# A change to a kernel

A Trainium2 kernel in raw Bass. Each change is traced through the code before it is run; then its result is given, and at the end why.

## The inputs

From the reference program:

~~~python
kernel_name = 'mk_adj_resnorm_d4_adj_256_e5f05c'
~~~

The reference program's inputs, by name, type and shape:

~~~text
x: float32 [128, 64, 256]
adj: float32 [64, 64]
L0_gnn_W1: float32 [256, 128]
L0_gnn_b1: float32 [128]
L0_gnn_W2: float32 [128, 256]
L0_gnn_b2: float32 [256]
L1_gnn_W1: float32 [512, 256]
L1_gnn_b1: float32 [512]
L1_gnn_g1: float32 [512]
L1_gnn_be1: float32 [512]
L1_gnn_W2: float32 [256, 512]
L1_gnn_b2: float32 [256]
L1_gnn_g2: float32 [256]
L1_gnn_be2: float32 [256]
L2_gnn_W_lin: float32 [256, 256]
L2_gnn_W_val: float32 [256, 256]
L2_gnn_a: float32 [4, 64]
L2_gnn_W_out: float32 [256, 256]
L2_gnn_src: int32 [512]
L2_gnn_dst: int32 [512]
L3_gnn_Wg0: float32 [256, 256]
L3_gnn_bg0: float32 [256]
L3_gnn_Wg1: float32 [256, 256]
L3_gnn_bg1: float32 [256]
L3_gnn_Wih: float32 [4, 1024, 256]
L3_gnn_Whh: float32 [4, 1024, 256]
L3_gnn_bih: float32 [4, 1024]
L3_gnn_bhh: float32 [4, 1024]
~~~

## The kernel

This version passes the check below. Parts that the changes do not touch are left out, as marked.

~~~python
from contextlib import ExitStack, contextmanager
import concourse.bass as bass
# ... lines 3 to 8 stand in the diff
AX = mybir.AxisListType.X
P = 128
N = 64
D = 256
# ... lines 13 to 15 left out
TIE = 2.0 ** -30
BIG = 1e30
ROOT2 = 2.0 ** 0.5
class Chain:
    def __init__(self, eng, sem, entries):
        self.eng, self.sem, self.entries, self.n, self.turns = eng, sem, entries, 0, 0
    def go(self, ins):
        ins.then_inc(self.sem, 1)
        self.n += 1
    def link(self, ins):
        self.go(ins)
        self.eng.wait_ge(self.sem, self.turns + self.n)
    @contextmanager
    def loop(self, count, per_turn, start=0):
        at, outer = self.n, self.turns
        self.eng.sem_inc(self.entries, 1)
        with self.eng.Fori(start, start + count) as i:
            self.turns = outer + (i - start) * per_turn
            yield i
            assert self.n - at == per_turn, (self.n - at, per_turn)
        self.n, self.turns = at + count * per_turn, outer
# ... lines 37 to 44 left out
def constant_tables():
# ... lines 46 to 48 left out
    parts = dict(eye=p == c, not_eye=p != c, below=p > c + 1, first=p == c + 1, from_first=p > c, tie=(c - p) * TIE, sub=c == p - 1, sup=c == p + 1)
# ... lines 50 to 53 left out
    return np.concatenate([parts[k].astype(np.float32) for k in TABLES], 1)
class Mem:
    def __init__(self, nc, ctx):
        self.nc, self.ctx = nc, ctx
        self.ps = ctx.enter_context(nc.psum_tensor("ps", [P, 8 * 512], F32))
    def sb(self, name, shape, dt=F32):
        return self.ctx.enter_context(self.nc.sbuf_tensor(name, shape, dt))
    def sem(self, name):
        return self.ctx.enter_context(self.nc.semaphore(name))
def scope(nc, ctx):
    held = []
    def sb(name, shape, dt=F32):
        return ctx.enter_context(nc.sbuf_tensor(name, shape, dt))
    def sem(name):
        held.append(ctx.enter_context(nc.semaphore(name)))
        return held[-1]
    def clear():
        with nc.Block() as block:
            @block.gpsimd
            def _(pool):
                for s in held:
                    pool.sem_clear(s)
    sem.clear = clear
    return sb, sem
def spectral_basis(nc, m, io):
    with ExitStack() as ctx:
        sb, sem = scope(nc, ctx)
        at, width = table_slices()
        tab = sb("tab", [N, width])
        T = {k: tab[:, a:b] for k, (a, b) in at.items()}
# ... lines 84 to 87 left out
        low = sb("low", [N, 2 * N])
        col = sb("col", [N, 64])
# ... lines 90 to 113 left out
        with nc.Block() as block:
            @block.sync
            def _(sp):
                sp.dma_start(tab[:, :], io["tables"]).then_inc(tables_in, 16)
                sp.dma_start(adj2[:, 0, :], io["adj"]).then_inc(adj_in, 16)
                sp.dma_start(adj2[:, 1, :], io["adj_t"]).then_inc(adj_in, 16)
                sp.wait_ge(tables_in, 16)
                sp.wait_ge(adj_in, 32)
                load_weights(m, io, sp)
                sp.wait_ge(bd_zero, 1)
                for h in range(2):
                    sp.dma_start(m.bd_adj[h * N:(h + 1) * N, h * N:(h + 1) * N], io["adj_t"]).then_inc(bd_adj_in, 16)
                sp.wait_ge(bd_adj_in, 32)
            @block.gpsimd
            def _(pool):
                pool.memset(m.bd_adj[:, :], 0.0).then_inc(bd_zero, 1)
                pool.wait_ge(tables_in, 16)
                pool.wait_ge(adj_in, 32)
                load_rows(m, io, pool)
                pool.memset(m.bd_u[:, :], 0.0).then_inc(bd_zero, 1)
                pool.memset(m.bd_ut[:, :], 0.0).then_inc(bd_zero, 1)
                pool.memset(m.bd_hat[:, :], 0.0).then_inc(bd_zero, 1)
            @block.scalar
            def _(act):
                act.wait_ge(sqrt_in, 1)
                act.activation(c(4, 2), c(2, 2), ACT.Sqrt).then_inc(sqrt_out, 1)
                with act.Fori(0, reflectors) as k:
                    act.wait_ge(square_out, k + 1)
                    act.activation(c(7), ps[0:N, 1536:1537], ACT.Sqrt).then_inc(sqrt_out, 1)
                with act.Fori(0, LEVELS) as l:
                    act.wait_ge(sq2_in, l * 2 + 1)
                    act.activation(c(59), c(58), ACT.Sqrt).then_inc(sq2_out, 1)
                    act.wait_ge(sq2_in, l * 2 + 2)
                    act.activation(c(59), c(58), ACT.Sqrt).then_inc(sq2_out, 1)
# ... lines 148 to 419 left out
G = 4
GROUPS = 16
TILES = G * GROUPS
ROWS = TILES * P
GR = G * P
# ... lines 425 to 443 left out
def layer_norm(nc, m, tag, out=None):
    with ExitStack() as ctx:
        sb, sem = scope(nc, ctx)
        var, root, inv, corr, shift = (sb(f"{tag}_{k}", [P, TILES]) for k in ("var", "root", "inv", "corr", "shift"))
        step, turns = sem(f"{tag}_step"), sem(f"{tag}_turns")
        var_in, root_out, scales_out = sem(f"{tag}_var_in"), sem(f"{tag}_root_out"), sem(f"{tag}_scales_out")
        even_done, odd_done, stored = sem(f"{tag}_even_done"), sem(f"{tag}_odd_done"), sem(f"{tag}_stored")
        with nc.Block() as block:
            @block.vector
            def _(dve):
                link = Chain(dve, step, turns).link
                nc.vector.tensor_scalar(var[:, :], m.mv[:, :, 1], EPS, None, ALU.add).then_inc(var_in, 1)
                dve.wait_ge(root_out, 1)
                inverse_root(nc, link, inv[:, :], root[:, :], var[:, :], corr[:, :])
                nc.vector.scalar_tensor_tensor(shift[:, :], m.mv[:, :, 0], -1.0, inv[:, :], ALU.mult, ALU.mult)\
                    .then_inc(scales_out, 1)
                with dve.Fori(0, TILES // 2) as i:
                    x = m.X[:, bass.ds(i * 2, 1), :]
                    nc.vector.tensor_scalar(x, x, m.mv[:, bass.ds(i * 2, 1), 0], inv[:, bass.ds(i * 2, 1)],
                                            ALU.subtract, ALU.mult).then_inc(even_done, 1)
            @block.scalar
            def _(act):
                act.wait_ge(var_in, 1)
                nc.scalar.activation(root[:, :], var[:, :], ACT.Sqrt).then_inc(root_out, 1)
                act.wait_ge(scales_out, 1)
                with act.Fori(0, TILES // 2) as i:
                    x = m.X[:, bass.ds(i * 2 + 1, 1), :]
                    nc.scalar.activation(x, x, ACT.Identity, bias=shift[:, bass.ds(i * 2 + 1, 1)],
                                         scale=inv[:, bass.ds(i * 2 + 1, 1)]).then_inc(odd_done, 1)
            if out is not None:
                @block.sync
                def _(sp):
                    view = out.rearrange("(t p) d -> p t d", p=P)
                    with sp.Fori(0, TILES // 8) as i:
                        sp.wait_ge(even_done, i * 4 + 4)
                        sp.wait_ge(odd_done, i * 4 + 4)
                        sp.dma_start(view[:, bass.ds(i * 8, 8), :], m.X[:, bass.ds(i * 8, 8), :]).then_inc(stored, 16)
                    sp.wait_ge(stored, 16 * (TILES // 8))
        sem.clear()
def load_rows(m, io, pool):
    rows = io["x"].rearrange("(t p) d -> p t d", p=P)
    for q in range(4):
        pool.dma_start(m.X[:, q * 16:(q + 1) * 16, :], rows[:, q * 16:(q + 1) * 16, :]).then_inc(m.x_in, 16)
# ... lines 487 to 492 stand in the diff
    mix_a = m.bd_u if first else m.bd_adj
    w1, w2 = (w["l0_w1"], w["l0_w2"]) if first else (w["l3_w0"], w["l3_w1"])
    b2 = w["l0_b2"] if first else w["l3_b1"]
    A_PS, B_PS, C_PS, D_PS = (ps[:, k * 1024:(k + 1) * 1024] for k in range(4))
    def chunked(bank):
        return bank.rearrange("p (c r) -> p c r", c=2)
    with ExitStack() as ctx:
        sb, sem = scope(nc, ctx)
# ... lines 501 to 508 left out
        xs_in, a_out, agg_in, b_out, pre_in, hid_in, c_out, mid_in, d_out, d_used = (
            sem(f"{tag}_{k}") for k in ("xs_in", "a_out", "agg_in", "b_out", "pre_in", "hid_in", "c_out", "mid_in",
                                        "d_out", "d_used"))
        ones_in, sums_out, sums_in = sem(f"{tag}_ones_in"), sem(f"{tag}_sums_out"), sem(f"{tag}_sums_in")
        step, turns = sem(f"{tag}_step"), sem(f"{tag}_turns")
        with nc.Block() as block:
            @block.gpsimd
            def _(pool):
                pool.wait_ge(m.x_in, 64)
                pool.tensor_copy(xs[:, :, :], m.X[:, 0:G, :]).then_inc(xs_in, 1)
                with pool.Fori(1, GROUPS) as i:
                    pool.wait_ge(a_out, i)
                    pool.tensor_copy(xs[:, :, :], m.X[:, bass.ds(i * G, G), :]).then_inc(xs_in, 1)
            @block.tensor
            def _(pe):
# ... lines 524 to 572 left out
            def _(act):
# ... lines 574 to 601 left out
            def _(dve):
                ch = Chain(dve, step, turns)
                if first:
                    dve.sem_inc(d_used, 1)
# ... lines 606 to 611 left out
                def bias_1(i):
                    dve.wait_ge(b_out, i + 1)
                    for h in range(2):
                        ins = nc.vector.scalar_tensor_tensor(
# ... lines 616 to 618 left out
                    ins.then_inc(pre_in, 1)
                def bias_2(i):
                    dve.wait_ge(c_out, i + 1)
                    nc.vector.tensor_tensor(mid[:, :, :], C_PS.rearrange("p (t d) -> p t d", t=G),
                                            b2[:, None, :].broadcast_to([P, G, D]), ALU.add).then_inc(mid_in, 1)
# ... lines 624 to 632 left out
                with ch.loop(GROUPS - 1, 2 * G + 1 if first else 0, start=1) as i:
                    bias_2(i - 1)
                    if first:
                        residual(i - 1)
                    else:
                        bias_1(i)
                bias_2(GROUPS - 1)
# ... lines 640 to 646 stand in the diff
    B_PS = ps[:, 1024:1024 + HC * GR]
    O_PS = [ps[:, 0:1024], ps[:, 1024:2048]]
    with ExitStack() as ctx:
        sb, sem = scope(nc, ctx)
        xs = sb("l1_xs", [P, G, D])
        hid = sb("l1_hid", [P, HC, GR])
        nrm = [sb(f"l1_nrm{s}", [P, 2, GR]) for s in range(2)]
        hstat = sb("l1_hstat", [P, HC, GROUPS, 6])
        ostat = sb("l1_ostat", [P, 2, GROUPS, 6])
        stat = sb("l1_stat", [P, G, 8])
        moments = sb("l1_moments", [P, HC + 2, 2])
        var, root, inv, corr, scale, mean, shift = (sb(f"l1_{k}", [P, HC + 2]) for k in
                                                    ("var", "root", "inv", "corr", "scale", "mean", "shift"))
        xs_in, a_out, agg_in, b_out, stats_in = (sem(f"l1_{k}") for k in ("xs_in", "a_out", "agg_in", "b_out",
                                                                          "stats_in"))
        b2_out, hid_in, c_out, out_in = (sem(f"l1_{k}") for k in ("b2_out", "hid_in", "c_out", "out_in"))
        nrm_in, turned, added = (sem(f"l1_{k}") for k in ("nrm_in", "turned", "added"))
# ... lines 664 to 669 stand in the diff
                pool.tensor_copy(xs[:, :, :], m.X[:, 0:G, :]).then_inc(xs_in, 1)
# ... lines 671 to 676 stand in the diff
                    pe.wait_ge(xs_in, i + 1)
                    for c in range(2):
                        for t in range(G):
                            mm = pe.matmul(A_PS[:, c * GR + t * P:c * GR + (t + 1) * P],
                                           xs[:, t, c * P:(c + 1) * P], m.bd_hat[:, :], start=True, stop=True)
                    mm.then_inc(a_out, 1)
                def hidden(i, done):
                    for h in range(HC):
                        if done is b_out:
                            pe.wait_ge(stats_in, i * HC + h + 1)
# ... lines 687 to 695 left out
                pe.wait_ge(agg_in, GROUPS)
                hidden(GROUPS - 1, b_out)
                def output(i):
                    for k in range(HC):
                        if k == 0:
                            pe.wait_ge(out_in, i + 1)
                        for h in range(2):
                            pe.wait_ge(hid_in, i * HC + k + 1)
# ... lines 704 to 706 left out
                pe.wait_ge(stats_in, GROUPS * HC + HC)
# ... lines 708 to 713 left out
                with pe.Fori(0, GROUPS // 2) as i:
                    for s in range(2):
# ... lines 716 to 721 left out
                        mm.then_inc(turned, 1)
            @block.scalar
            def _(act):
# ... lines 725 to 729 left out
                nc.scalar.activation(root[:, 0:HC], var[:, 0:HC], ACT.Sqrt).then_inc(root_out, 1)
                act.wait_ge(scales_in, 1)
                with act.Fori(0, GROUPS) as i:
                    for h in range(HC):
                        act.wait_ge(b2_out, i * HC + h + 1)
                        nc.scalar.activation(hid[:, h, :], B_PS[:, h * GR:(h + 1) * GR], ACT.Relu,
                                             bias=shift[:, h:h + 1], scale=scale[:, h:h + 1]).then_inc(hid_in, 1)
                act.wait_ge(var_in, 2)
                nc.scalar.activation(root[:, HC:], var[:, HC:], ACT.Sqrt).then_inc(root_out, 1)
                act.wait_ge(scales_in, 2)
                def norm_out(i, s):
                    for c in range(2):
                        ins = nc.scalar.activation(nrm[s][:, c, :], T[:, c, bass.ds(i * GR, GR)], ACT.Identity,
                                                   bias=shift[:, HC + c:HC + c + 1], scale=scale[:, HC + c:HC + c + 1])
                    ins.then_inc(nrm_in, 1)
                norm_out(0, 0)
                norm_out(1, 1)
                with act.Fori(1, GROUPS // 2) as i:
                    for s in range(2):
                        act.wait_ge(turned, i * 2 + s - 1)
                        norm_out(i * 2 + s, s)
            @block.vector
            def _(dve):
                ch = Chain(dve, step, turns)
                link = ch.link
# ... lines 755 to 766 stand in the diff
                        link(nc.vector.bn_aggr(moments[:, h, :], stats[:, h - a, :, :]))
                    q = slice(a, b)
                    ts(var[:, q], moments[:, q, 1], EPS, None, ALU.add).then_inc(var_in, 1)
                    dve.wait_ge(root_out, 1 if a == 0 else 2)
                    inverse_root(nc, link, inv[:, q], root[:, q], var[:, q], corr[:, q])
                    link(tt(scale[:, q], inv[:, q], w["l1_g"][:, q], ALU.mult))
                    link(tt(mean[:, q], moments[:, q, 0], w["l1_b"][:, q], ALU.add))
# ... lines 774 to 780 stand in the diff
                    dve.sem_inc(turns, 1)
                    for h in range(2):
                        nc.vector.bn_stats(ostat[:, h, bass.ds(i, 1), :], C_PS[:, h * GR:(h + 1) * GR])\
                            .then_inc(ostat_in, 1)
                    nc.vector.tensor_copy(T[:, :, bass.ds(i * GR, GR)], C_PS.rearrange("p (c r) -> p c r", c=2))\
                        .then_inc(out_in, 1)
                dve.wait_ge(ostat_in, GROUPS * 2)
                scales(HC, HC + 2, ostat)
                dve.sem_inc(added, 2)
                with ch.loop(GROUPS // 2, 2 * (2 * G + 1)) as i:
                    for s in range(2):
                        dve.wait_ge(turned, i * 2 + s + 1)
                        x = m.X[:, bass.ds(i * (2 * G) + s * G, G), :]
                        tt(x, O_PS[s].rearrange("p (t d) -> p t d", t=G), x, ALU.add).then_inc(added, 1)
                        dve.wait_ge(added, i * 2 + s + 3)
# ... lines 796 to 798 left out
EDGES = 512
# ... lines 800 to 804 left out
def graph_attention(nc, m, io):
    ps, w = m.ps, m.weights
    def bank(k, n=1):
        return ps[:, k * 512:(k + n) * 512]
    with ExitStack() as ctx:
        sb, sem = scope(nc, ctx)
# ... lines 811 to 813 left out
        rows = sb("rows", [P, 2, EDGES])
# ... lines 815 to 838 left out
        xs_in, turned, xt_in, q_out, v_out, xq_in, v_in, ws_in, gather_out, sum_in, leaky_in, score_out = (
# ... lines 840 to 844 left out
        staged, y_out, yt_in, o_out, added = (sem(f"l2_{k}") for k in ("staged", "y_out", "yt_in", "o_out", "added"))
        w_kept = sem("l2_w_kept")
        step, turns, pe_turns, pool_turns = (sem(f"l2_{k}") for k in ("step", "turns", "pe_turns", "pool_turns"))
        with nc.Block() as block:
            @block.sync
            def _(sp):
                sp.dma_start(ends_i[:, :, :], io["edge_ends"]).then_inc(edges_in, 16)
                sp.dma_start(rows_i[:, :, :], io["edge_rows"]).then_inc(edges_in, 16)
                sp.dma_start(log_a[:, :], io["adj_row"].broadcast_to([P, N * N])).then_inc(adj_in, 16)
            @block.gpsimd
            def _(pool):
                with pool.Fori(0, BLOCKS) as q:
                    with pool.Fori(0, BT) as t:
                        pool.wait_ge(turned, q * BT + t + 1)
                        pool.tensor_copy(xs[:, :], m.X[:, bass.ds(q * BT + t, 1), :]).then_inc(xs_in, 1)
                    pool.wait_ge(w_kept, (q + 1) * CHUNKS + 2)
                    pool.sem_inc(pool_turns, 1)
                    with pool.Fori(0, BT // 2) as i:
                        for s in range(2):
                            pool.wait_ge(y_out, q * BT + i * 2 + s + 1)
                            pool.tensor_copy(vs[s], value[:, bass.ds(i * 2 + s, 1), :]).then_inc(staged, 1)
            @block.tensor
            def _(pe):
# ... lines 868 to 975 left out
            def _(act):
# ... lines 977 to 984 left out
                with act.Fori(0, BLOCKS) as q:
# ... lines 986 to 1020 left out
                    def stage_weights(t, s):
                        act.wait_ge(y_out, q * BT + t + 1)
                        for b in range(2):
                            nc.scalar.activation(ws[s][:, :, b, :], attn[:, bass.ds(t, 1), :, :], ACT.Copy,
                                                 scale=of_batch[:, b:b + 1]).then_inc(ws_in, 1)
# ... lines 1026 to 1041 left out
            def _(dve):
                ch = Chain(dve, step, turns)
# ... lines 1044 to 1083 left out
                with ch.loop(BLOCKS, EC + 4 + CHUNKS * (soften + finish) + BT * (tile_steps + query_steps)) as q:
# ... lines 1085 to 1107 left out
                    def less_maximum(k):
# ... lines 1109 to 1119 left out
                        tt(x, x, top[:, :, None].broadcast_to([P, NODES, N]), ALU.subtract).then_inc(less_max, 1)
# ... lines 1121 to 1134 left out
                    with ch.loop(BT // 2, 2 * tile_steps) as i:
                        for s in range(2):
# ... lines 1137 to 1139 left out
                            tt(x, bank(2 * s + 1)[:, None, 0:D], x, ALU.add).then_inc(added, 1)
                            dve.wait_ge(added, u + 3)
# ... lines 1142 to 1145 left out
def window_batches(p):
    nb = P
    while nb * (N // p) > 512 or P % nb:
        nb -= 1
    return nb
def skip_lstms(nc, m, io):
# ... lines 1152 to 1171 stand in the diff
            return nb, nw, nb * nw, P // nb
        units, gates, groups = [0], [0], [0]
        for p in range(1, SKIPS + 1):
            n = shape(p)[3]
# ... lines 1176 to 1186 left out
        with nc.Block() as block:
            @block.sync
            def _(sp):
                sp.dma_start(bias2[:, 0, :], io["l3_bih"]).then_inc(bias_in, 16)
                sp.dma_start(bias2[:, 1, :], io["l3_bhh"]).then_inc(bias_in, 16)
# ... lines 1192 to 1203 stand in the diff
                    nb, nw, C, n = shape(p)
                    pe.wait_ge(wx_in, 16 * p)
# ... lines 1206 to 1221 stand in the diff
                                pe.wait_ge(wh_in, 16 * (p - 1))
                            if t:
                                pe.wait_ge(state_in, units[p - 1] + i * (2 * p) + 2 * t)
                                for q in order:
# ... lines 1226 to 1233 stand in the diff
            @block.scalar
            def _(act):
                act.sem_inc(gates_free, 2)
                act.wait_ge(bias_sum, 1)
                for p in range(1, SKIPS + 1):
                    nb, nw, C, n = shape(p)
                    with act.Fori(0, n) as i:
                        for t, c, order, u, g in each_unit(p):
                            unit = units[p - 1] + i * (2 * p) + u
                            act.wait_ge(state_in_primed, unit + 1)
                            for j, q in enumerate(order):
                                act.wait_ge(gates_out, gates[p - 1] + i * (8 * p - 2) + g + j + 1)
# ... lines 1246 to 1252 stand in the diff
                            act.wait_ge(cell_in, unit + 1)
                            nc.scalar.activation(tanh_c[c][:, 0:C], cell[:, c, 0:C], ACT.Tanh).then_inc(tanh_in, 1)
            @block.vector
            def _(dve):
# ... lines 1257 to 1267 stand in the diff
                            dve.wait_ge(gates_in, at + 2)
                            if t == 0:
                                tt(cell[:, c, 0:C], gi, gg, ALU.mult).then_inc(cell_in, 1)
                            else:
                                tt(gi, gi, gg, ALU.mult).then_inc(step, 1)
                                dve.wait_ge(gates_in, at + 3)
                                tt(gf, gf, cell[:, c, 0:C], ALU.mult).then_inc(step, 1)
                                ch.n += 2
                                dve.wait_ge(step, ch.turns + ch.n)
                                tt(cell[:, c, 0:C], gi, gf, ALU.add).then_inc(cell_in, 1)
# ... lines 1278 to 1284 stand in the diff
            def _(pool):
                pool.sem_inc(kept, 1)
                for p in range(1, SKIPS + 1):
                    nb, nw, C, n = shape(p)
# ... lines 1289 to 1298 stand in the diff
def turn_and_add(nc, m):
    ps, T = m.ps, m.T
    O_PS = [ps[:, 0:1024], ps[:, 1024:2048]]
    with ExitStack() as ctx:
# ... lines 1303 to 1326 stand in the diff
                                mm = pe.transpose(O_PS[s][:, t * D + c * P:t * D + (c + 1) * P],
                                                  fixed[s][:, c, t * P:(t + 1) * P], m.weights["eye"])
                        mm.then_inc(turned, 1)
            @block.vector
            def _(dve):
                ch = Chain(dve, step, turns)
                dve.sem_inc(added, 2)
                with ch.loop(GROUPS // 2, 2 * (2 * G + 1)) as i:
# ... lines 1335 to 1341 stand in the diff
        sem.clear()
def program(nc, io, out):
    with ExitStack() as ctx:
        m = Mem(nc, ctx)
        m.bd_u, m.bd_ut, m.bd_hat, m.bd_adj = (m.sb(k, [P, P]) for k in ("bd_u", "bd_ut", "bd_hat", "bd_adj"))
# ... lines 1347 to 1352 stand in the diff
        m.weights_in, m.x_in = m.sem("weights_in"), m.sem("x_in")
        m.weights_total = 16 * len(m.weights)
        spectral_basis(nc, m, io)
        two_products(nc, m, "l0", True)
# ... lines 1357 to 1363 stand in the diff
        with ExitStack() as inner:
            m.T = inner.enter_context(nc.sbuf_tensor("T3", [P, 2, ROWS], F32))
            two_products(nc, m, "l3", False)
            skip_lstms(nc, m, io)
            turn_and_add(nc, m)
        layer_norm(nc, m, "n3", out)
WEIGHTS = dict(l0_w1=[2, P], l0_w2=[1, D], l0_b1=[1], l0_b2=[D], eye=[P],
# ... lines 1371 to 1373 left out
def kernel(**inputs):
# ... lines 1375 to 1378 left out
    def chunks(w):
        return w.reshape(-1, P, w.shape[-1]).transpose(1, 0, 2)
# ... lines 1381 to 1384 left out
    head_vectors = np.zeros((P, 2, P), np.float32)
    for h in range(HEADS):
        head_vectors[h % 2 * N:(h % 2 + 1) * N, h // 2, h % 2] = a["L2_gnn_a"][h]
    given = dict(
        adj=a["adj"], adj_t=a["adj"].T, tables=constant_tables(), x=a["x"].reshape(ROWS, D),
        l0_w1=chunks(a["L0_gnn_W1"]), l0_w2=chunks(a["L0_gnn_W2"]), l0_b1=column(a["L0_gnn_b1"]),
        l0_b2=everywhere(a["L0_gnn_b2"]), eye=np.eye(P, dtype=np.float32),
# ... lines 1392 to 1399 stand in the diff
        l2_node=np.stack([np.where(np.arange(P) // N == b, np.arange(P) % N, -1) for b in range(2)], 1)
        .astype(np.float32),
        edge_ends=np.stack([a[k].reshape(EC, P).T for k in ("L2_gnn_src", "L2_gnn_dst")], 1),
        edge_rows=everywhere(np.stack([a["L2_gnn_src"], a["L2_gnn_dst"]])),
        l1_b=column(np.concatenate([a["L1_gnn_b1"], a["L1_gnn_b2"]])),
        l1_g=column(np.concatenate([a["L1_gnn_g1"], a["L1_gnn_g2"]])),
        l1_be=column(np.concatenate([a["L1_gnn_be1"], a["L1_gnn_be2"]])),
    )
    nc = bacc.Bacc("TRN2", target_bir_lowering=False, num_devices=1)
    io, arrays = {}, {}
    for name, v in given.items():
        v = np.ascontiguousarray(v)
# ... lines 1412 to 1417 stand in the diff
~~~

## The check

Each version is built for the chip and then run in the instruction-level simulator with its race detector on. The run must end, and the outputs must be finite and agree with the reference within bounds. A version can fail by a data race, a semaphore race, a deadlock, NaN or inf, wrong values, a read of memory that it has not written, or a refusal by the build. The simulator fills memory that was never written with NaN and refuses most reads of bytes that still belong to an earlier tile.

## Change 1, to the kernel above

~~~diff
--- before.py
+++ after.py
@@ -3,6 +3,7 @@
 from concourse import mybir
 F32 = mybir.dt.float32
 BF16 = mybir.dt.bfloat16
+F16 = mybir.dt.float16
 I32 = mybir.dt.int32
 ALU = mybir.AluOpType
 ACT = mybir.ActivationFunctionType
@@ -487,6 +488,74 @@
 def load_weights(m, io, sp):
     for k, v in m.weights.items():
         sp.dma_start(v, io[k]).then_inc(m.weights_in, 16)
+HALVES_TOP = 2.0 ** 14
+SPLITS = 3
+class WeightSplit:
+    WIDTH = 8 * D
+    SLICE = SPLITS * 2 * WIDTH // GROUPS
+    def __init__(self, nc, m, io, sb, sem):
+        self.nc, self.m, self.io = nc, m, io
+        self.raw = sb("split_raw", [P, self.WIDTH])
+        self.halves = sb("split_halves", [P, 2, self.WIDTH], F16)
+        self.extreme = sb("split_extreme", [P, 2, GROUPS])
+        self.largest = sb("split_largest", [P, 2])
+        self.every = sb("split_every", [P, P])
+        self.raw_in, self.raw_used, self.halves_in, self.stored = (
+            sem(f"split_{k}") for k in ("raw_in", "raw_used", "halves_in", "stored"))
+        self.largest_in, self.bounced, self.every_in, self.scale_in, self.step = (
+            sem(f"split_{k}") for k in ("largest_in", "bounced", "every_in", "scale_in", "step"))
+    def slot(self, s):
+        return self.raw[:, s * self.SLICE:(s + 1) * self.SLICE]
+    def loads_and_stores(self, sp):
+        weights = self.io["l3_split"]
+        for n in range(GROUPS):
+            if n:
+                sp.wait_ge(self.raw_in, n * 16)
+            if n > 1:
+                sp.wait_ge(self.raw_used, n - 1)
+            sp.dma_start(self.slot(n % 2), weights[:, n * self.SLICE:(n + 1) * self.SLICE]).then_inc(self.raw_in, 16)
+        sp.wait_ge(self.largest_in, 1)
+        sp.dma_start(self.io["largest"], self.largest[:, 0:1]).then_inc(self.bounced, 16)
+        sp.wait_ge(self.bounced, 16)
+        sp.dma_start(self.every[:, :], self.io["largest"].rearrange("q a -> (q a)").partition_broadcast(P))\
+            .then_inc(self.every_in, 16)
+        sp.wait_ge(self.raw_in, GROUPS * 16)
+        for n in range(SPLITS * 2):
+            sp.wait_ge(self.raw_used, GROUPS + n)
+            sp.dma_start(self.raw[:, :], weights[:, n * self.WIDTH:(n + 1) * self.WIDTH]).then_inc(self.raw_in, 16)
+            sp.wait_ge(self.halves_in, n + 1)
+            sp.dma_start(self.io["split"][n], self.halves[:, :, :]).then_inc(self.stored, 16)
+            sp.wait_ge(self.stored, 16 * (n + 1))
+    def slice_extremes(self, dve, n, s, carrier):
+        dve.wait_ge(self.raw_in, (n + 1) * 16)
+        dve.sem_inc(carrier, 1)
+        dve.tensor_reduce(self.extreme[:, 0, bass.ds(n, 1)], self.slot(s), AX, ALU.max)
+        dve.tensor_reduce(self.extreme[:, 1, bass.ds(n, 1)], self.slot(s), AX, ALU.min).then_inc(self.raw_used, 1)
+    def send_largest(self, dve, link):
+        dve.wait_ge(self.raw_used, GROUPS)
+        link(dve.tensor_reduce(self.largest[:, 0:1], self.extreme[:, 0, :], AX, ALU.max))
+        link(dve.tensor_reduce(self.largest[:, 1:2], self.extreme[:, 1, :], AX, ALU.min))
+        dve.scalar_tensor_tensor(self.largest[:, 0:1], self.largest[:, 1:2], -1.0, self.largest[:, 0:1], ALU.mult, ALU.max)\
+            .then_inc(self.largest_in, 1)
+    def find_scale(self, dve, link):
+        dve.wait_ge(self.every_in, 16)
+        link(dve.tensor_reduce(self.largest[:, 1:2], self.every[:, :], AX, ALU.max))
+        link(dve.tensor_scalar(self.largest[:, 1:2], self.largest[:, 1:2], 1e-30, 1.0 / HALVES_TOP, ALU.max, ALU.mult))
+        dve.reciprocal(self.m.split_scale[:, :], self.largest[:, 1:2]).then_inc(self.scale_in, 1)
+    def split(self, pool):
+        pool.wait_ge(self.scale_in, 1)
+        for n in range(SPLITS * 2):
+            pool.wait_ge(self.raw_in, 16 * (GROUPS + n + 1))
+            if n:
+                pool.wait_ge(self.stored, 16 * n)
+            raw, high, low = self.raw[:, :], self.halves[:, 0, :], self.halves[:, 1, :]
+            pool.tensor_scalar(raw, raw, self.m.split_scale[:, 0:1], None, ALU.mult).then_inc(self.step, 1)
+            pool.wait_ge(self.step, n * 2 + 1)
+            pool.tensor_copy(high, raw).then_inc(self.step, 1)
+            pool.wait_ge(self.step, n * 2 + 2)
+            pool.tensor_tensor(low, raw, high, ALU.subtract).then_inc(self.halves_in, 1)
+            pool.wait_ge(self.halves_in, n + 1)
+            pool.sem_inc(self.raw_used, 1)
 def two_products(nc, m, tag, first):
     ps, w = m.ps, m.weights
     heads = 1 if first else 2
@@ -640,7 +709,7 @@
                 if first:
                     residual(GROUPS - 1)
         sem.clear()
-def batch_normed(nc, m):
+def batch_normed(nc, m, io):
     ps, w, T = m.ps, m.weights, m.T
     HC = 4
     A_PS, C_PS = ps[:, 0:1024], ps[:, 0:1024]
@@ -664,6 +733,7 @@
         var_in, root_out, scales_in, ostat_in = (sem(f"l1_{k}") for k in ("var_in", "root_out", "scales_in",
                                                                           "ostat_in"))
         step, turns = sem("l1_step"), sem("l1_turns")
+        split = WeightSplit(nc, m, io, sb, sem)
         with nc.Block() as block:
             @block.gpsimd
             def _(pool):
@@ -671,6 +741,10 @@
                 with pool.Fori(1, GROUPS) as i:
                     pool.wait_ge(a_out, i)
                     pool.tensor_copy(xs[:, :, :], m.X[:, bass.ds(i * G, G), :]).then_inc(xs_in, 1)
+                split.split(pool)
+            @block.sync
+            def _(sp):
+                split.loads_and_stores(sp)
             @block.tensor
             def _(pe):
                 def mix(i):
@@ -755,12 +829,15 @@
                 tt, ts, stt = nc.vector.tensor_tensor, nc.vector.tensor_scalar, nc.vector.scalar_tensor_tensor
                 dve.wait_ge(m.weights_in, m.weights_total)
                 dve.sem_inc(stats_in, HC)
-                with dve.Fori(0, GROUPS) as i:
-                    for h in range(HC):
-                        dve.wait_ge(b_out, i * HC + h + 1)
-                        dve.sem_inc(turns, 1)
-                        nc.vector.bn_stats(hstat[:, h, bass.ds(i, 1), :], B_PS[:, h * GR:(h + 1) * GR])\
-                            .then_inc(stats_in, 1)
+                with dve.Fori(0, GROUPS // 2) as i2:
+                    for s in range(2):
+                        i = i2 * 2 + s
+                        for h in range(HC):
+                            dve.wait_ge(b_out, i * HC + h + 1)
+                            dve.sem_inc(turns, 1)
+                            nc.vector.bn_stats(hstat[:, h, bass.ds(i, 1), :], B_PS[:, h * GR:(h + 1) * GR])\
+                                .then_inc(stats_in, 1)
+                        split.slice_extremes(dve, i, s, turns)
                 dve.wait_ge(stats_in, GROUPS * HC + HC)
                 def scales(a, b, stats):
                     for h in range(a, b):
@@ -774,7 +851,9 @@
                     link(tt(shift[:, q], w["l1_b"][:, q], mean[:, q], ALU.subtract))
                     link(tt(shift[:, q], shift[:, q], scale[:, q], ALU.mult))
                     tt(shift[:, q], shift[:, q], w["l1_be"][:, q], ALU.add).then_inc(scales_in, 1)
+                split.send_largest(dve, link)
                 scales(0, HC, hstat)
+                split.find_scale(dve, link)
                 dve.sem_inc(out_in, 1)
                 with dve.Fori(0, GROUPS) as i:
                     dve.wait_ge(c_out, i + 1)
@@ -1152,20 +1231,26 @@
     ps, T = m.ps, m.T
     with ExitStack() as ctx:
         sb, sem = scope(nc, ctx)
-        wx = [sb(f"wx{s}", [P, 2, 4 * D]) for s in range(2)]
-        wh = sb("wh", [P, 2, 4 * D])
+        wx = [sb(f"wx{s}", [P, 8 * D]) for s in range(2)]
+        wh = sb("wh", [P, 8 * D])
+        scale = sb("lstm_scale", [P, 2])
         bias2 = sb("lstm_bias2", [P, 2, SKIPS * 8])
         bias = sb("lstm_bias", [P, SKIPS * 8])
         gate = [[sb(f"gate{s}{g}", [P, 512]) for g in range(4)] for s in range(2)]
         cell = sb("cell", [P, 2, 512])
         tanh_c = [gate[c][0] for c in range(2)]
-        state = [sb(f"state{s}", [P, 2, 512]) for s in range(2)]
+        state = [sb(f"state{s}", [P, 2, 2, 512], F16) for s in range(2)]
         bias_in, bias_sum = sem("lstm_bias_in"), sem("lstm_bias_sum")
         wx_in, wh_in = sem("wx_in"), sem("wh_in")
         gates_out, gates_in, gates_free = sem("lstm_gates_out"), sem("lstm_gates_in"), sem("lstm_gates_free")
         cell_in, tanh_in, state_in, kept = sem("cell_in"), sem("tanh_in"), sem("state_in"), sem("state_kept")
         state_in_primed, pool_turns = sem("state_in_primed"), sem("lstm_pool_turns")
         p_done, step, turns, pe_turns = sem("lstm_p_done"), sem("lstm_step"), sem("lstm_turns"), sem("lstm_pe_turns")
+        def split_weights(tile):
+            return tile[:, :].bitcast(F16).rearrange("p (s k m) -> p s k m", s=2, k=2)
+        def split_rows():
+            return T[:, :, :].bitcast(F16).rearrange("p k (b s n) -> p k b s n", s=2, n=N)
+        parts = ((0, 0), (0, 1), (1, 0))
         def shape(p):
             nb = window_batches(p)
             nw = N // p
@@ -1192,12 +1277,16 @@
                 for p in range(1, SKIPS + 1):
                     if p > 2:
                         sp.wait_ge(p_done, p - 2)
-                    sp.dma_start(wx[p % 2][:, :, :], io["l3_wih"][p - 1]).then_inc(wx_in, 16)
+                    source = io["l3_wx1"] if p == 1 else io["split"][(p - 2) * 2]
+                    target = wx[1][:, :].rearrange("p (k m) -> p k m", k=2) if p == 1 else \
+                        wx[p % 2][:, :].bitcast(F16).rearrange("p (s m) -> p s m", s=2)
+                    sp.dma_start(target, source).then_inc(wx_in, 16)
                     sp.wait_ge(wx_in, 16 * p)
                     if p > 1:
                         if p > 2:
                             sp.wait_ge(p_done, p - 1)
-                        sp.dma_start(wh[:, :, :], io["l3_whh"][p - 1]).then_inc(wh_in, 16)
+                        sp.dma_start(wh[:, :].bitcast(F16).rearrange("p (s m) -> p s m", s=2), io["split"][(p - 2) * 2 + 1])\
+                            .then_inc(wh_in, 16)
             @block.tensor
             def _(pe):
                 for p in range(1, SKIPS + 1):
@@ -1206,16 +1295,25 @@
                     if p > 1:
                         pe.wait_ge(kept, groups[p - 1] + 1)
                     with pe.Fori(0, n) as i:
-                        rows = T[:, :, :].rearrange("p k (b n) -> p k b n", n=N)
+                        if p == 1:
+                            rows = T[:, :, :].rearrange("p k (b n) -> p k b n", n=N)
+                            w_x = wx[1][:, :].rearrange("p (k m) -> p k m", k=2)
+                        else:
+                            rows, w_x, w_h = split_rows(), split_weights(wx[p % 2]), split_weights(wh)
                         for t, c, order, u, g in each_unit(p):
                             pe.wait_ge(gates_free, units[p - 1] + i * (2 * p) + u + 1)
                             for q in order:
                                 bank = ps[:, (c * 4 + q) * 512:(c * 4 + q) * 512 + C]
                                 col = q * D + c * P
+                                nodes = slice(t, t + (nw - 1) * p + 1, p)
                                 for k in range(2):
-                                    x = rows[:, k, bass.ds(i * nb, nb), t:t + (nw - 1) * p + 1:p]
-                                    mm = pe.matmul(bank.rearrange("p (b w) -> p b w", w=nw), wx[p % 2][:, k, col:col + P],
-                                                   x, start=k == 0, stop=k == 1 and t == 0)
+                                    for a, b in parts if p > 1 else parts[:1]:
+                                        x = rows[:, k, bass.ds(i * nb, nb), b, nodes] if p > 1 else \
+                                            rows[:, k, bass.ds(i * nb, nb), nodes]
+                                        weight = w_x[:, a, k, col:col + P] if p > 1 else w_x[:, k, col:col + P]
+                                        mm = pe.matmul(bank.rearrange("p (b w) -> p b w", w=nw), weight, x,
+                                                       start=k == 0 and a + b == 0,
+                                                       stop=t == 0 and k == 1 and (p == 1 or a == 1))
                                 if t == 0:
                                     mm.then_inc(gates_out, 1)
                             if t == 1:
@@ -1226,8 +1324,10 @@
                                     bank = ps[:, (c * 4 + q) * 512:(c * 4 + q) * 512 + C]
                                     col = q * D + c * P
                                     for k in range(2):
-                                        mm = pe.matmul(bank, wh[:, k, col:col + P], state[(t - 1) % 2][:, k, 0:C],
-                                                       start=False, stop=k == 1)
+                                        for a, b in parts:
+                                            mm = pe.matmul(bank, w_h[:, a, k, col:col + P],
+                                                           state[(t - 1) % 2][:, b, k, 0:C], start=False,
+                                                           stop=k == 1 and a == 1)
                                     mm.then_inc(gates_out, 1)
                     pe.wait_ge(state_in, units[p])
                     pe.sem_inc(p_done, 1)
@@ -1246,7 +1346,8 @@
                                 ins = nc.scalar.activation(
                                     gate[c][q][:, 0:C], ps[:, (c * 4 + q) * 512:(c * 4 + q) * 512 + C],
                                     ACT.Tanh if q == 2 else ACT.Sigmoid,
-                                    bias=bias[:, (p - 1) * 8 + q * 2 + c:(p - 1) * 8 + q * 2 + c + 1])
+                                    bias=bias[:, (p - 1) * 8 + q * 2 + c:(p - 1) * 8 + q * 2 + c + 1],
+                                    scale=scale[:, min(p, 2) - 1:min(p, 2)])
                                 ins.then_inc(gates_in, 1)
                             act.wait_ge(gates_in, gates[p - 1] + i * (8 * p - 2) + g + len(order))
                             act.sem_inc(gates_free, 1)
@@ -1257,11 +1358,14 @@
                 tt = nc.vector.tensor_tensor
                 dve.wait_ge(bias_in, 32)
                 dve.sem_inc(state_in_primed, 2)
+                ch = Chain(dve, step, turns)
+                ch.link(nc.vector.memset(scale[:, :], 1.0))
+                ch.link(nc.vector.tensor_scalar(scale[:, 1:2], m.split_scale[:, :], HALVES_TOP, None, ALU.mult))
+                ch.link(nc.vector.reciprocal(scale[:, 1:2], scale[:, 1:2]))
                 tt(bias[:, :], bias2[:, 0, :], bias2[:, 1, :], ALU.add).then_inc(bias_sum, 1)
-                ch = Chain(dve, step, turns)
                 for p in range(1, SKIPS + 1):
                     nb, nw, C, n = shape(p)
-                    with ch.loop(n, 4 * (p - 1)) as i:
+                    with ch.loop(n, 4 * (p - 1) + 4 * p) as i:
                         for t, c, order, u, g in each_unit(p):
                             gi, gf, gg, go = (gate[c][q][:, 0:C] for q in range(4))
                             unit, at = units[p - 1] + i * (2 * p) + u, gates[p - 1] + i * (8 * p - 2) + g
@@ -1278,7 +1382,10 @@
                             if t == (p - 1) % 2 and c == 0:
                                 dve.wait_ge(kept, groups[p - 1] + i + 1)
                             dve.wait_ge(tanh_in, unit + 1)
-                            tt(state[t % 2][:, c, 0:C], go, tanh_c[c][:, 0:C], ALU.mult).then_inc(state_in, 1)
+                            h, high, low = tanh_c[c][:, 0:C], *(state[t % 2][:, s, c, 0:C] for s in range(2))
+                            ch.link(nc.vector.scalar_tensor_tensor(h, go, HALVES_TOP, h, ALU.mult, ALU.mult))
+                            ch.link(nc.vector.tensor_copy(high, h))
+                            tt(low, h, high, ALU.subtract).then_inc(state_in, 1)
                             dve.wait_ge(state_in, unit + 1)
                             dve.sem_inc(state_in_primed, 1)
             @block.gpsimd
@@ -1289,10 +1396,12 @@
                     with pool.Fori(0, n) as i:
                         pool.wait_ge(state_in, units[p - 1] + (i + 1) * (2 * p))
                         pool.sem_inc(pool_turns, 1)
-                        rows = T[:, :, :].rearrange("p k (b n) -> p k b n", n=N)
+                        rows = split_rows()
                         for k in range(2):
-                            ins = pool.tensor_copy(rows[:, k, bass.ds(i * nb, nb), p - 1:p - 1 + (nw - 1) * p + 1:p],
-                                                   state[(p - 1) % 2][:, k, 0:C].rearrange("p (b w) -> p b w", w=nw))
+                            for s in range(2):
+                                ins = pool.tensor_copy(
+                                    rows[:, k, bass.ds(i * nb, nb), s, p - 1:p - 1 + (nw - 1) * p + 1:p],
+                                    state[(p - 1) % 2][:, s, k, 0:C].rearrange("p (b w) -> p b w", w=nw))
                         ins.then_inc(kept, 1)
                 pool.wait_ge(kept, groups[SKIPS] + 1)
         sem.clear()
@@ -1303,24 +1412,30 @@
         sb, sem = scope(nc, ctx)
         fixed = [sb(f"turn_fixed{s}", [P, 2, GR]) for s in range(2)]
         stat = sb("turn_stat", [P, G, 8])
-        fixed_in, turned, added, step, turns = (sem(f"turn_{k}") for k in ("fixed_in", "turned", "added", "step",
-                                                                         "turns"))
+        fixed_in, turned, added, step, turns, pool_turns = (
+            sem(f"turn_{k}") for k in ("fixed_in", "turned", "added", "step", "turns", "pool_turns"))
         with nc.Block() as block:
-            @block.scalar
-            def _(act):
-                def copy(i, s):
-                    nc.scalar.copy(fixed[s][:, :, :], T[:, :, bass.ds(i * GR, GR)]).then_inc(fixed_in, 1)
-                copy(0, 0)
-                copy(1, 1)
-                with act.Fori(1, GROUPS // 2) as i:
+            @block.gpsimd
+            def _(pool):
+                batches = GR // N
+                halves = T[:, :, :].bitcast(F16).rearrange("p k (b s n) -> p k b s n", s=2, n=N)
+                def join(i, s):
+                    for k in range(2):
+                        q = bass.ds(i * batches, batches)
+                        pool.tensor_tensor(fixed[s][:, k, :].rearrange("p (b n) -> p b n", n=N), halves[:, k, q, 0, :],
+                                           halves[:, k, q, 1, :], ALU.add).then_inc(fixed_in, 1)
+                join(0, 0)
+                join(1, 1)
+                with pool.Fori(1, GROUPS // 2) as i:
                     for s in range(2):
-                        act.wait_ge(turned, i * 2 + s - 1)
-                        copy(i * 2 + s, s)
+                        pool.wait_ge(turned, i * 2 + s - 1)
+                        pool.sem_inc(pool_turns, 1)
+                        join(i * 2 + s, s)
             @block.tensor
             def _(pe):
                 with pe.Fori(0, GROUPS // 2) as i:
                     for s in range(2):
-                        pe.wait_ge(fixed_in, i * 2 + s + 1)
+                        pe.wait_ge(fixed_in, (i * 2 + s + 1) * 2)
                         pe.wait_ge(added, i * 2 + s + 1)
                         for t in range(G):
                             for c in range(2):
@@ -1335,7 +1450,8 @@
                     for s in range(2):
                         dve.wait_ge(turned, i * 2 + s + 1)
                         x = m.X[:, bass.ds(i * (2 * G) + s * G, G), :]
-                        nc.vector.tensor_tensor(x, O_PS[s].rearrange("p (t d) -> p t d", t=G), x, ALU.add)\
+                        nc.vector.scalar_tensor_tensor(x, O_PS[s].rearrange("p (t d) -> p t d", t=G),
+                                                       1.0 / HALVES_TOP, x, ALU.mult, ALU.add)\
                             .then_inc(added, 1)
                         dve.wait_ge(added, i * 2 + s + 3)
                         row_statistics(nc, ch, m, stat, i * (2 * G) + s * G, G)
@@ -1347,6 +1463,7 @@
         m.root_deg2 = m.sb("root_deg2", [P, 1])
         m.X = m.sb("X", [P, TILES, D])
         m.mv = m.sb("mv", [P, TILES, 2])
+        m.split_scale = m.sb("split_scale", [P, 1])
         m.weights = {}
         for k, shape in WEIGHTS.items():
             m.weights[k] = m.sb(k, [P] + shape)[(slice(None),) * (1 + len(shape))]
@@ -1357,7 +1474,7 @@
         layer_norm(nc, m, "n0")
         with ExitStack() as inner:
             m.T = inner.enter_context(nc.sbuf_tensor("T1", [P, 2, ROWS], F32))
-            batch_normed(nc, m)
+            batch_normed(nc, m, io)
         layer_norm(nc, m, "n1")
         graph_attention(nc, m, io)
         layer_norm(nc, m, "n2")
@@ -1392,8 +1509,9 @@
         l1_w1=chunks(a["L1_gnn_W1"].T), l1_w2=chunks(a["L1_gnn_W2"].T),
         l3_w0=chunks(a["L3_gnn_Wg0"]), l3_w1=chunks(a["L3_gnn_Wg1"]), l3_b0=column(a["L3_gnn_bg0"]),
         l3_b1=everywhere(a["L3_gnn_bg1"]), l3_bih=column(a["L3_gnn_bih"]), l3_bhh=column(a["L3_gnn_bhh"]),
-        l3_wih=a["L3_gnn_Wih"].reshape(4, 4 * D, 2, P).transpose(0, 3, 2, 1),
-        l3_whh=a["L3_gnn_Whh"].reshape(4, 4 * D, 2, P).transpose(0, 3, 2, 1),
+        l3_wx1=chunks(a["L3_gnn_Wih"][0].T),
+        l3_split=np.concatenate([chunks(a[k][p].T).reshape(P, 8 * D) for p in range(1, 4)
+                                 for k in ("L3_gnn_Wih", "L3_gnn_Whh")], 1),
         l2_wqv=np.concatenate([chunks(a["L2_gnn_W_lin"].T), chunks(a["L2_gnn_W_val"].T)], 2),
         l2_wo=chunks(a["L2_gnn_W_out"].T), l2_a=head_vectors, adj_row=a["adj"].reshape(1, N * N),
         l2_nodes=everywhere(np.arange(N, dtype=np.float32)),
@@ -1412,6 +1530,8 @@
         arrays[f"in_{name}"] = v
         io[name] = nc.dram_tensor(f"in_{name}", v.shape, mybir.dt.from_np(v.dtype), kind="ExternalInput").ap()
     out = nc.dram_tensor("out", (ROWS, D), F32, kind="ExternalOutput").ap()
+    io["split"] = nc.dram_tensor("split", (SPLITS * 2, P, 2, 8 * D), F16, kind="Internal").ap()
+    io["largest"] = nc.dram_tensor("largest", (P, 1), F32, kind="Internal").ap()
     program(nc, io, out)
     r = run_bass_kernel_spmd(nc, [arrays], core_ids=[0])
     return r.results[0]["out"].reshape(a["x"].shape)
~~~

### Trace

1. The diff, in order.
   - F16 is added.
   - `WeightSplit` is new: tiles raw, halves, extreme, largest, every; nine semaphores; SP, DVE and Pool parts.
   - `batch_normed` takes `io`, gains an SP block and a Pool tail, has its statistics loop unrolled by two, and gains `send_largest` and `find_scale`.
   - `skip_lstms`: `wx`, `wh` become flat, `state` is F16 with a high/low axis, `scale` is new, T is viewed as halves, three products replace one, and the state update has three ops.
   - `turn_and_add`: Pool `join` replaces ACT copies, the PE wait doubles, and the add rescales.
   - `program` and `kernel`: `split_scale`, `l3_wx1`, `l3_split`, and DRAM `split` and `largest`.

2. Slices. `SLICE` = 3·2·2048/16 = 768; slots are columns 0:768 and 768:1536 of a 2048-wide tile. `l3_split` has 6·2048 = 12288 = 16·768 columns, so the last slice ends at the edge.
   - SP trips: n=0 loads slot 0. n=1 waits `raw_in` 16 and loads slot 1. n=2 waits 32 and `raw_used` 1, so slice 0's reductions are done. n=15 waits `raw_used` 14, and slice 13 was the previous user of slot 1.
   - Could two DMAs share `raw_in` in flight? No: each load waits for the full count of the one before.
   - The max reduction carries no increment of its own, but the Trainium skill states VectorE's queue is strict FIFO, and the min reduction after it increments. `send_largest` waits 16 before reading `extreme`, whose 16 columns are then written.

3. The largest value. DVE links both reductions, then combines into `largest[:, 0:1]` and increments `largest_in`. SP stores, waits `bounced` 16, and only then reads DRAM back. That matters, because the skill's DMA page says two DMAs on one queue are not ordered. `find_scale` waits `every_in` 16, so its write of column 1 follows the combine that read it. Scale becomes 2^14 / max.
   Could the engines wait in a ring? DVE needs SP, SP needs `largest_in`, already issued before `scales(0, HC, ...)`. Pool waits `scale_in` only after its last `xs` copy, and nothing later in the block needs Pool. No ring exists.

4. Splitting, n = 0, 3, 5. SP waits `raw_used` 16, 19, 21 and loads all of raw; `raw_in` reaches 272, 320, 352, which Pool awaits as 16·(17+n). Pool's `step` waits are 1/2, 7/8, 11/12. `high` is overwritten after `stored` 16n. SP stores after `halves_in` n+1, and Pool raises `raw_used` only after its own wait on `halves_in`.
   Do Pool's increments of `raw_used` mix with DVE's? Pool starts after `scale_in`, which follows DVE's wait for 16. Each Pool op is waited for before its result is read. Values stay within 16384, and residues within 8, so fp16 holds them.

5. Statistics loop. i = i2·2+s gives 0..15; `b_out` waits are i·4+h+1 and `stats_in` totals 64 plus 4. PE's waits see the same sequence. `send_largest` and `find_scale` use `link`, whose base is counted dynamically, so the later `ch.loop` stays consistent.

6. Weight layout. `chunks(W.T)` is [P, 2, 1024], flattened (k m). DRAM `split[n]` is [P, 2, 2048]; the loads into `wx`, `wh` bitcast to 4096 halves viewed (s m), and `split_weights` reads (s k m) with m = 1024. Index (p−2)·2 is Wih and the next is Whh, matching the concatenation. For p=1, `wx[1]` takes fp32 `l3_wx1`, read as fp32. The last split store was waited for in an earlier block.

7. T's format. A batch is 64 fp32 words = 256 bytes, and as halves 2·64·2 = 256 bytes. With p=1, nb=8: Pool overwrites batches 8i..8i+7 after `state_in` reaches 2(i+1), when the matmuls reading them have ended. PE may already read group i+1, other bytes. p=1 covers nodes 0..63, so all of T is split after it. PE at p=2 waits `kept` for every group.
   p=3 leaves node 63, nodes 2,5,..,62 being rewritten; node 63 keeps an earlier result that is already in halves.

8. Matmuls. For p>1 each bank gets k=0: (0,0) with start, (0,1), (1,0), then k=1, three more. Only the first has start. Recurrent ones have start False and stop at k=1, a=1, the last in order. Both operands are F16 and output fp32 PSUM, C ≤ 512, one bank. Scaling: weights carry s and inputs 2^14; ACT applies 1/(s·2^14) for p≥2 and 1 for p=1. Bias is added after scale, as the ScalarE page states, so it stays unscaled.

9. `scale` writes. The memset, multiply and reciprocal are linked, then `bias_sum` is incremented, on which ACT waits. So the first ACT read of column 0 or 1 finds it written.

10. State update. Steps per trip: 2 for each of the 2(p−1) units with t>0, plus 2 for each of 2p units: 4(p−1)+4p, the new constant (p=1: 4; p=4: 28).
    `h` is scaled in place, linked, copied to `high`, linked, and `low` increments `state_in`. Could ACT refill `gate[c][0]` meanwhile? ACT waits `state_in_primed` unit+1, needing units up to unit−2 done, and the increment now follows `low`. (How `each_unit` orders c is left out, but the gate tiles' reuse distance is unchanged.)
    Could `high` overwrite state Pool still reads? At t=(p−1)%2 `kept` is waited for first. For p=2, t=0, the buffer is the one p=1 saved, with no wait there; PE's entry wait on all of p=1's `kept` holds back the gates and hence this write.

11. Turning. GR/64 = 8 batches per join, two increments. PE tile 0 waits 2, tile 7 waits 16, tile 15 waits 32. Join j waits `turned` j−1, so transpose j−2 has left `fixed[s]`. Pool touches only SBUF. The DVE op has one PSUM input and multiplies by 2^−14, undoing the state scale.

12. Space. `batch_normed` grows by 8192+8192+512+128+8 bytes, to about 39 KiB of its own beside T; the LSTM phase holds over 52 KiB beside an equal T and grows by 12 bytes with the new persistent scalar. The widest phase barely moves. The new semaphores are in `held` and cleared.

13. Weighing. The riskiest access is Pool rewriting T as halves while PE still reads fp32 rows; `pool.wait_ge(state_in, units[p - 1] + (i + 1) * (2 * p))` and disjoint batches close it. No count, layout or scale was found wrong. What remains is the builder's acceptance of bitcast views and strided F16 operands, on which nothing printed speaks against. The forecast is a pass.

Verdict before the run: it passes the check (chance of passing: 82 in 100).

### Result

The version passed the check.

## Why change 1 passed

A near version failed with a semaphore race:

~~~text
SemaphoreRace: DVE (I-1642) waits for semaphore $163 split_raw_in >= 16, which can be met by SP (I-1224) (incremented it to 16) and also by SP (I-1225) (incremented it to 32): on hardware the wait may pass after either.
~~~

From that version to this one:

~~~diff
--- before.py
+++ after.py
@@ -510,4 +510,6 @@
         weights = self.io["l3_split"]
         for n in range(GROUPS):
+            if n:
+                sp.wait_ge(self.raw_in, n * 16)
             if n > 1:
                 sp.wait_ge(self.raw_used, n - 1)
@@ -518,4 +520,5 @@
         sp.dma_start(self.every[:, :], self.io["largest"].rearrange("q a -> (q a)").partition_broadcast(P))\
             .then_inc(self.every_in, 16)
+        sp.wait_ge(self.raw_in, GROUPS * 16)
         for n in range(SPLITS * 2):
             sp.wait_ge(self.raw_used, GROUPS + n)
~~~

The place that could most easily have broken is `raw_in`, one semaphore counting loads into two alternating slots. In the near version the only brake was `if n > 1: sp.wait_ge(self.raw_used, n - 1)`, so the loads for n = 0 and n = 1 were both in flight.

DVE's first wait, `dve.wait_ge(self.raw_in, (n + 1) * 16)`, asks for 16. The message says SP (I-1224) or SP (I-1225) can meet it. By the code these are the loads of slices 0 and 1.

The passing version adds `if n: sp.wait_ge(self.raw_in, n * 16)`. Load 1 starts only at 16, and load 15 only at 240, so each multiple of 16 names one load.

The rule comes from the message, and the Trainium skill's DMA page agrees. A DMA's 16 increments come from engines that finish independently, so a second DMA can fill the first one's count and leave stale bytes.

The added `sp.wait_ge(self.raw_in, GROUPS * 16)` says the same for the first whole-tile load. By the code it looks implied already: `raw_used` at 16 follows DVE's wait for 256. Dropping it alone was not run. For a later whole-tile load n, `raw_used` at 16 + n follows Pool's `pool.wait_ge(self.raw_in, 16 * (GROUPS + n + 1))` of its trip n − 1, which asks for 16 · (16 + n), the full count of the load before.

On a chip. No chip run of this version is shown, and a pass in the simulator leaves that open.

The trace in hindsight. The forecast was right. Step 2 decided it: it asked whether two DMAs share `raw_in` in flight and closed this with the wait the near version lacks. One clause of step 3 is false: it says that nothing later in the block needs Pool, but SP's whole-tile part waits for `halves_in` and, from its second trip on, for `raw_used` counts that Pool raises. No ring follows, since SP's first whole-tile load needs only DVE's 16 counts and each later one needs only Pool's previous trip.

Recounted and matching: 16 · 768 = 12288 columns, `raw_in` 272, 320 and 352, 4 and 28 steps per trip, `fixed_in` 2, 16 and 32, and 17032 added bytes.

Step 13 ranked the rewrite of T as riskiest; the near run shows `raw_in` was at least as exposed. Steps 10 and 12 lean partly on left-out lines, the order in `each_unit` and the widest phase. The result settles step 13's doubt about bitcast views and strided F16 operands for the build and simulator only.

To carry over. When DMAs into alternating buffers share one semaphore, check for each wait on it that every DMA which the wait does not count is issued after that wait or after the full count it asks for. A buffer-reuse wait that starts at the third load leaves the first two in flight together.
